# A change to a kernel

A Trainium2 kernel in raw Bass. Each change is traced through the code before it is run; then its result is given, and at the end why.

## The inputs

From the reference program:

~~~python
kernel_name = 'mk_prb_d1_jaxref_r8_84e0dd'
~~~

The reference program's inputs, by name, type and shape:

~~~text
L0_attn_x: float32 [4, 512, 256]
L0_attn_Wq: float32 [256, 256]
L0_attn_Wk: float32 [64, 256]
L0_attn_Wv: float32 [64, 256]
L0_attn_Wp: float32 [256, 256]
L0_ffn_gate_w: float32 [16, 256]
L0_ffn_w_gate_up: float32 [16, 256, 352]
L0_ffn_w_down: float32 [16, 176, 256]
L0_ffn_shared_gate_up: float32 [256, 704]
L0_ffn_shared_down: float32 [352, 256]
~~~

## The kernel

This version passes the check below.

~~~python
from contextlib import ExitStack
import numpy as np
import concourse.bass as bass
from concourse import mybir
F32 = mybir.dt.float32
F32R = mybir.dt.float32r
BF16 = mybir.dt.bfloat16
I32 = mybir.dt.int32
U32 = mybir.dt.uint32
ALU = mybir.AluOpType
ACT = mybir.ActivationFunctionType
AX = mybir.AxisListType.X
P = 128
NB, T, D = 4, 512, 256
NT = NB * T // P
NE, NI, NS = 16, 176, 352
HI = NI // 2
NTILE = 2 * NB * T // P + NE - 1
CW = 256 + 64 + 64 + NE
NEG = -3.0e38
YR = 4
EPS = 1e-5
SH = (128, 128, 96)
WHEN = {}
LAT = 230
def ready(*after):
    t = 0
    for tok in after:
        if isinstance(tok, list):
            t = max(t, ready(*tok))
        else:
            t = max(t, WHEN[tok[0].name, tok[1]])
    return t
class Lane:
    def __init__(self, sem):
        self.sem, self.n, self.ops, self.t = sem, 0, [], 0
    def do(self, fn, *after, ns=100):
        self.n += 1
        self.ops.append((after, fn, self.sem, 1))
        self.t = max(self.t, ready(*after)) + ns
        WHEN[self.sem.name, self.n] = self.t + LAT
        return (self.sem, self.n)
    def dma(self, fn, count, *after, ns=60, lat=2300):
        count.n += 16
        self.ops.append((after, fn, count.sem, 16))
        self.t = max(self.t, ready(*after)) + ns
        WHEN[count.sem.name, count.n] = self.t + lat
        return (count.sem, count.n)
    def wait(self, *after):
        self.ops.append((after, None, None, 0))
    def issue(self, eng):
        reached = {}
        for after, fn, sem, inc in self.ops:
            for tok in after:
                for s, v in tok if isinstance(tok, list) else [tok]:
                    if reached.get(s.name, 0) < v:
                        eng.wait_ge(s, v)
                        reached[s.name] = v
            if fn is not None:
                fn(eng).then_inc(sem, inc)
class Count:
    def __init__(self, sem):
        self.sem, self.n = sem, 0
def build(nc, a):
    WHEN.clear()
    with ExitStack() as ctx:
        def sb(name, shape, dt, where=ctx):
            return where.enter_context(nc.sbuf_tensor("t_" + name, shape, dt))
        def sem(name):
            return ctx.enter_context(nc.semaphore("s_" + name))
        def counts(name, n):
            return [Count(sem(f"{name}{i}")) for i in range(n)]
        pe, dve, act, pool, sp = (Lane(sem(n)) for n in ("pe", "dve", "act", "pool", "sp"))
        xn_d = nc.dram_tensor("xn_d", (NB * T, D), F32).ap()
        ps = ctx.enter_context(nc.psum_tensor("ps", [P, 8, 512], F32))
        free = [[] for _ in range(8)]
        wcat = sb("wcat", [P, 2, CW], F32)
        wp = sb("wp", [P, 2, D], F32)
        wsg = sb("wsg", [P, 2, 2 * NS], F32)
        wsd = sb("wsd", [P, 3, D], F32)
        idf = sb("idf", [P, P], F32)
        idb = sb("idb", [P, P], BF16)
        idr = sb("idr", [P, P], F32R)
        cmask = sb("cmask", [P, P], BF16)
        tri = sb("tri", [P, P], BF16)
        oneb = sb("oneb", [P, P], BF16)
        cosv = sb("cosv", [P, 4, 16], F32)
        sinv = sb("sinv", [P, 4, 16], F32)
        iota = sb("iota", [P, P], F32)
        iof = sb("iof", [P, 64], F32)
        tri16 = sb("tri16", [P, NE, NE], F32)
        posc = sb("posc", [P, NTILE], F32)
        tokc = sb("tokc", [P, 2 * NT], F32)
        xnT = sb("xnT", [P, 2, NB * T], F32)
        vaug = sb("vaug", [P, NT, 4, 32], F32)
        att = sb("att", [P, NT, D], F32)
        stt = sb("stt", [P, NT, 6], F32)
        mv = sb("mv", [P, NT, 2], F32)
        ve = sb("ve", [P, NT], F32)
        sd = sb("sd", [P, NT], F32)
        r0 = sb("r0", [P, NT], F32)
        r1 = sb("r1", [P, NT], F32)
        rs = sb("rs", [P, NT], F32)
        lg = sb("lg", [P, NT, NE], F32)
        m8 = sb("m8", [P, NT, 8], F32)
        i8 = sb("i8", [P, NT, 8], U32)
        ef = sb("ef", [P, 2, NT], F32)
        zz = sb("zz", [P, NT], F32)
        rz = sb("rz", [P, NT], F32)
        e2 = sb("e2", [P, NT], F32)
        ne = sb("ne", [P, NE], F32)
        nt = sb("nt", [P, NE], F32)
        off = sb("off", [P, NE], F32)
        cend = sb("cend", [P, NE], F32)
        phf = sb("phf", [P, 2 * NT], F32)
        plf = sb("plf", [P, 2 * NT], F32)
        tokv = sb("tokv", [P, 2 * NT], F32)
        wv = sb("wv", [P, 2, NT], F32)
        gw = sb("gw", [P, 2 * NTILE], F32)
        gidx = sb("gidx", [P, NTILE], U32)
        sidx = sb("sidx", [P, NTILE], U32)
        es = sb("es", [1, NTILE], F32)
        eo = sb("eo", [1, 2, NTILE], I32)
        oT = sb("oT", [P, 2, 512], F32)
        rd = sb("rd", [P, 2, 4, 4], F32)
        mhl = sb("mhl", [P, 2, 4, 8], F32R)
        nm = sb("nm", [P, 2, 4, 4], F32)
        mT = sb("mT", [8, 2, 512], F32)
        rope = ExitStack()
        t1 = sb("t1", [P, 2, 20, 16], F32, rope)
        t2 = sb("t2", [P, 2, 20, 16], F32, rope)
        rq = sb("rq", [P, 2, 20, 16], F32, rope)
        rope.close()
        A1 = sb("A1", [P, 2, NT, NE], F32)
        Ab = sb("Ab", [P, NT, NE], BF16)
        lz = sb("lz", [P, NT, NE], F32)
        pe_ = sb("pe_", [P, NT, NE], F32)
        pq = sb("pq", [P, 2, NT, NE], F32)
        gt = sb("gt", [P, NE, NE], F32)
        early = ExitStack()
        ec = sb("ec", [1, NTILE, NE], F32, early)
        early.close()
        ohp = sb("ohp", [P, 4, P], F32)
        oht = sb("oht", [P, 4, 2 * NTILE], F32)
        ph = sb("ph", [P, 2 * NT], U32)
        pl = sb("pl", [P, 2 * NT], U32)
        posu = sb("posu", [P, 2 * NT], U32)
        posf = sb("posf", [P, 2, NT], F32)
        sg = sb("sg", [P, 2, NS], F32)
        hh = sb("hh", [P, 2, NS], F32)
        hT = sb("hT", [P, 2, 3, P], F32)
        xr = sb("xr", [P, 2, D], F32)
        aT = sb("aT", [P, 2, 2, P], F32)
        fo = sb("fo", [P, 2, D], F32)
        inner = ExitStack()
        qst = sb("qst", [P, 8, 16, 64], F32R, inner)
        kst = sb("kst", [P, 8, 4, 64], F32R, inner)
        xb = sb("xb", [P, 2, 4, D], F32, inner)
        xn = sb("xn", [P, 4, D], F32, inner)
        sq = sb("sq", [P, 3, P], F32, inner)
        QS = sb("QS", [P, 3, 4, 512], F32R, inner)
        KS = sb("KS", [P, 3, 512], F32R, inner)
        PT = sb("PT", [P, 3, 4, 512], F32, inner)
        inner.close()
        wgu = sb("wgu", [P, NE, 2, 2 * NI], F32)
        wdn = sb("wdn", [HI, NE, 2, D], F32)
        XG = 4
        xg = sb("xg", [P, XG, D], F32)
        xgT = sb("xgT", [P, 2, 2, P], F32)
        yo = sb("yo", [P, YR, D], F32)
        c_x = counts("x", 4)
        c_w = Count(sem("w"))
        c_k = Count(sem("k"))
        c_l = Count(sem("l"))
        c_z = Count(sem("z"))
        c_s = Count(sem("s"))
        x_v = a["x"].rearrange("(b i p) d -> b p i d", i=4, p=P)
        ld_x = [None] * 4
        def load_x(b, *after):
            ld_x[b] = sp.dma(lambda e: e.dma_start(xb[:, b % 2, :, :], x_v[b]), c_x[b], *after)
        load_x(0)
        w_ok = sp.dma(lambda e: e.dma_start(wcat[:], a["wcat"].rearrange("(k p) n -> p k n", p=P)), c_w)
        id_ok = sp.dma(lambda e: e.dma_start(idf[:], a["idf"]), c_l)
        load_x(1)
        for t, n in ((cosv, "cosv"), (sinv, "sinv"), (sq, "sq"), (iof, "iof"), (tri16, "tri16"), (posc, "posc"), (tokc, "tokc")):
            k_ok = sp.dma(lambda e, t=t, n=n: e.dma_start(t[:], a[n]), c_k)
        sp.dma(lambda e: e.dma_start(wp[:], a["wpT"].rearrange("(k p) n -> p k n", p=P)), c_s)
        sp.dma(lambda e: e.dma_start(wsg[:], a["wsg"].rearrange("(k p) n -> p k n", p=P)), c_s)
        sp.dma(lambda e: e.dma_start(wsd[:, 0:2, :], a["wsd"][0:256, :].rearrange("(k p) n -> p k n", p=P)), c_s)
        s_ok = sp.dma(lambda e: e.dma_start(wsd[0:96, 2, :], a["wsd"][256:NS, :]), c_s)
        dve.do(lambda e: e.tensor_copy(idb[:], idf[:]), id_ok)
        idr_ok = dve.do(lambda e: e.tensor_copy(idr[:], idf[:]), id_ok)
        for n, t in enumerate((cmask, tri, iota)):
            sq_ok = dve.do(lambda e, n=n, t=t: e.tensor_copy(t[:], sq[:, n, :]), k_ok)
        v_one = pool.do(lambda e: e.memset(vaug[:, :, :, 16:32], 1.0))
        b_one = pool.do(lambda e: e.memset(oneb[:], 1.0))
        k_one = [dve.do(lambda e, s=s: e.memset(KS[64:66, s, :].bitcast(F32), 1.0)) for s in range(3)]
        ring = [0, 1, 4, 5, 7]
        def take(bank=None):
            return bank if bank is not None else min(ring, key=lambda k: ready(free[k]))
        def at(after, bank=None):
            return lambda: max(ready(*after), ready(free[bank]) if bank is not None else
                               min(ready(free[k]) for k in ring))
        def blocked(cond, then):
            return lambda: None if cond() else then()
        def order(chains, until):
            live = [[g, next(g, "end")] for g in chains]
            need = [c for c, u in zip(live, until) if u]
            while any(c[1] != "end" for c in need):
                best = None
                for c in live:
                    t = None if c[1] == "end" else c[1]()
                    if t is not None:
                        t = max(t, pe.t + 80)
                        if best is None or t < best[0]:
                            best = (t, c)
                best[1][1] = next(best[1][0], "end")
        c_xn = counts("xn", NB)
        xn_ok = [None] * NT
        xn_wr = [None] * NB
        xT_ok = [None] * NT
        xn_read = [None] * NB
        q_read = [None] * 16
        k_read = [None] * 16
        rot_free = [None, None]
        qk_ok = [None] * NT
        v_ok = [None] * NT
        lg_ok = [None] * NT
        rq_free = [[], []]
        n_ok = [None] * NB
        def stats(b):
            s = slice(4 * b, 4 * b + 4)
            for j in range(4):
                st = dve.do(lambda e, j=j: e.bn_stats(out=stt[:, 4 * b + j, :], in_=xb[:, b % 2, j, :]), ld_x[b])
            for j in range(4):
                ag = dve.do(lambda e, j=j: e.bn_aggr(out=mv[:, 4 * b + j, :], in_=stt[:, 4 * b + j, :]), st)
            v = dve.do(lambda e: e.tensor_scalar(ve[:, s], mv[:, s, 1], EPS, None, ALU.add), ag)
            q = act.do(lambda e: e.activation(sd[:, s], ve[:, s], ACT.Sqrt), v)
            c = dve.do(lambda e: e.reciprocal(r0[:, s], sd[:, s]), q)
            c = dve.do(lambda e: e.tensor_tensor(r1[:, s], r0[:, s], r0[:, s], ALU.mult), c)
            c = dve.do(lambda e: e.tensor_tensor(r1[:, s], r1[:, s], ve[:, s], ALU.mult), c)
            c = dve.do(lambda e: e.tensor_scalar(r1[:, s], r1[:, s], -0.5, 1.5, ALU.mult, ALU.add), c)
            n_ok[b] = dve.do(lambda e: e.tensor_tensor(rs[:, s], r1[:, s], r0[:, s], ALU.mult), c)
        def norm(b):
            prior = [xn_wr[b - 1], xn_read[b - 1]] if b >= 1 else []
            for j in range(4):
                i = 4 * b + j
                xn_ok[i] = dve.do(lambda e, j=j, i=i: e.tensor_scalar(
                    xn[:, j, :], xb[:, b % 2, j, :], mv[:, i, 0:1], rs[:, i:i + 1], ALU.subtract, ALU.mult),
                    n_ok[b], *prior, ns=323)
            xn_wr[b] = sp.dma(lambda e: e.dma_start(
                xn_d.rearrange("(b i p) d -> b p i d", i=4, p=P)[b], xn[:]), c_xn[b], xn_ok[4 * b + 3])
        def turn(pair, bank):
            b, j = pair // 2, 2 * (pair % 2)
            for n in range(4):
                last = pe.do(lambda e, n=n: e.transpose(
                    ps[:, bank, n * P:(n + 1) * P],
                    xn[:, j + n % 2, (n // 2) * P:(n // 2 + 1) * P], idf[:]),
                    id_ok, xn_ok[2 * pair + 1], free[bank], ns=107)
            xn_read[b] = last
            c0 = 2 * pair * P
            ok = act.do(lambda e: e.copy(xnT[:, :, c0:c0 + 2 * P],
                                         ps[:, bank, :].rearrange("p (k t) -> p k t", k=2)), last, ns=478)
            free[bank] = [ok]
            xT_ok[2 * pair] = xT_ok[2 * pair + 1] = ok
        def project(i, bank):
            for k in range(2):
                mm = pe.do(lambda e, k=k: e.matmul(ps[:, bank, 0:CW], xnT[:, k, i * P:(i + 1) * P], wcat[:, k, :],
                                                   start=k == 0, stop=k == 1), w_ok, xT_ok[i], free[bank], ns=667)
            qk = ps[:, bank, 0:320].rearrange("p (h d) -> p h d", d=16)
            s, z = i % 2, i % 8
            cs = cosv[:, i % 4, :].unsqueeze(1).broadcast_to([P, 20, 16])
            dve.do(lambda e: e.tensor_tensor(t1[:, s], qk, cs, ALU.mult), mm, k_ok, ns=402)
            for o in range(2):
                sn = sinv[:, i % 4, 8 * o:8 * o + 8].unsqueeze(1).broadcast_to([P, 20, 8])
                d = dve.do(lambda e, o=o, sn=sn: e.tensor_tensor(
                    t2[:, s, :, 8 * o:8 * o + 8], qk[:, :, 8 - 8 * o:16 - 8 * o], sn, ALU.mult), mm, ns=235)
            v_ok[i] = act.do(lambda e: e.copy(
                vaug[:, i, :, 0:16], ps[:, bank, 320:384].rearrange("p (h d) -> p h d", d=16)), d)
            lg_ok[i] = act.do(lambda e: e.copy(lg[:, i, :], ps[:, bank, 384:CW]), d)
            free[bank] = [d, lg_ok[i]]
            old = [q_read[4 * (i // 4 - 2) + 3], k_read[4 * (i // 4 - 2) + 3]] if i >= 8 else []
            c = dve.do(lambda e: e.tensor_tensor(rq[:, s], t1[:, s], t2[:, s], ALU.add), d, rq_free[s], ns=402)
            qq = qst[:, z].rearrange("p h (r d) -> p h r d", d=16)
            q2 = rq[:, s, 0:16, :].unsqueeze(2).broadcast_to([P, 16, 2, 16])
            h1 = act.do(lambda e: e.copy(qq[:, :, 0:4:2, :], q2), c, *old, ns=520)
            kk = kst[:, z].rearrange("p h (r d) -> p h r d", d=16)
            h2 = act.do(lambda e: e.copy(
                kk[:, :, 0:4:3, :], rq[:, s, 16:20, :].unsqueeze(2).broadcast_to([P, 4, 2, 16])), c, *old, ns=200)
            pool.do(lambda e: e.tensor_tensor(qq[:, :, 1:4:2, :], q2, qq[:, :, 0:4:2, :].bitcast(F32),
                                              ALU.subtract), h1, ns=1225)
            qk_ok[i] = pool.do(lambda e: e.tensor_tensor(
                kk[:, :, 1:3, :], rq[:, s, 16:20, :].unsqueeze(2).broadcast_to([P, 4, 2, 16]),
                kk[:, :, 0:1, :].bitcast(F32).broadcast_to([P, 4, 2, 16]), ALU.subtract), h2, ns=417)
            rq_free[s] = [qk_ok[i]]
        def batch(b, banks):
            if b >= 1:
                yield blocked(lambda: xn_read[b - 1] is None or n_ok[b] is None, lambda: dve.t)
                norm(b)
            for p in range(2):
                bank = banks[p] if banks else None
                yield at([xn_ok[4 * b + 2 * p + 1]], bank)
                turn(2 * b + p, take(bank))
            for j in range(4):
                bank = banks[2 + j] if banks else None
                if b >= 2:
                    yield blocked(lambda: k_read[4 * (b - 2) + 3] is None, lambda: 0)
                yield at([xT_ok[4 * b + j]], bank)
                project(4 * b + j, take(bank))
        c_m = counts("m", 3)
        c_mt = [None] * 16
        st_read = [None] * 16
        pt_free = [[], [], []]
        npt = [0]
        o_ok = [None] * 16
        att_ok = [None] * 16
        mT_free = [[], []]
        dups, nm_ok = {}, {}
        def turn_qk(u):
            b, g, r = u // 4, u % 4, u % 3
            yield blocked(lambda: qk_ok[4 * b + 3] is None or (u >= 3 and st_read[u - 3] is None), lambda: 0)
            prior = [st_read[u - 3]] if u >= 3 else []
            got = []
            for hp in range(2):
                yield at([qk_ok[4 * b + 3]])
                bk = take()
                for tb in range(4):
                    z = (4 * b + tb) % 8
                    h = 4 * g + 2 * hp
                    src = qst[:, z, h:h + 2, :].rearrange("p h r -> p (h r)")
                    last = pe.do(lambda e, src=src, tb=tb, bk=bk: e.transpose(
                        ps[:, bk, tb * P:(tb + 1) * P].bitcast(F32R), src, idr[:]),
                        qk_ok[4 * b + tb], idr_ok, free[bk], ns=55)
                if hp == 1:
                    q_read[u] = last
                c1 = act.do(lambda e, hp=hp, bk=bk: e.copy(QS[0:64, r, 2 * hp, :], ps[0:64, bk, :]),
                            last, *prior, ns=478)
                c2 = dve.do(lambda e, hp=hp, bk=bk: e.tensor_copy(QS[0:64, r, 2 * hp + 1, :], ps[64:128, bk, :]),
                            last, *prior, ns=598)
                free[bk] = [c1, c2]
                got += [c1, c2]
            yield at([qk_ok[4 * b + 3]])
            bk = take()
            for tb in range(4):
                z = (4 * b + tb) % 8
                last = pe.do(lambda e, tb=tb, z=z, bk=bk: e.transpose(
                    ps[0:64, bk, tb * P:(tb + 1) * P].bitcast(F32R), kst[:, z, g, :], idr[:]), free[bk], ns=55)
            k_read[u] = last
            c1 = act.do(lambda e, bk=bk: e.copy(KS[0:64, r, :], ps[0:64, bk, :]), last, *prior, ns=478)
            free[bk] = [c1]
            dups[u] = got + [c1]
        def scores(u):
            r, w = u % 3, u % 2
            yield blocked(lambda: u not in dups or (u >= 2 and c_mt[u - 2] is None), lambda: 0)
            for tb in range(4):
                n = (tb + 1) * P
                per = 4 // (tb + 1) if tb < 2 else 1
                for h0 in range(0, 4, per):
                    yield at(dups[u])
                    bank = take()
                    view = ps[:, bank, 0:per * n].rearrange("p (j n) -> p j n", n=n)
                    mk = cmask[:].unsqueeze(1).broadcast_to([P, per, P])
                    pe.do(lambda e, view=view, mk=mk, n=n: e.matmul(
                        view[:, :, n - P:n], idb[:], mk, start=True, stop=True, skip_group_check=True),
                        sq_ok, free[bank], ns=max(per * 55, 107))
                    for j in range(per):
                        mm = pe.do(lambda e, j=j, h0=h0, tb=tb, n=n, bank=bank: e.matmul(
                            ps[:, bank, j * n:(j + 1) * n], QS[0:64, r, h0 + j, tb * P:(tb + 1) * P], KS[0:64, r, 0:n],
                            start=False, stop=True, skip_group_check=True), dups[u], ns=max(n / 2.4, 107))
                    d = dve.do(lambda e, view=view, tb=tb, h0=h0, per=per: e.tensor_reduce(
                        out=nm[:, w, tb, h0:h0 + per], in_=view, axis=AX, op=ALU.max, negate=True), mm,
                        ns=60 + per * n)
                    free[bank] = [d]
            mr = mhl[:, w]
            c = dve.do(lambda e: e.tensor_copy(mr[:, :, 0:4], nm[:, w]), d)
            c = dve.do(lambda e: e.tensor_tensor(mr[:, :, 4:8], nm[:, w], mr[:, :, 0:4].bitcast(F32), ALU.subtract), c)
            nm_ok[u] = c
        def shift(u):
            r, w = u % 3, u % 2
            yield blocked(lambda: u not in nm_ok, lambda: 0)
            c = nm_ok[u]
            yield at([c])
            bk = take()
            for tb in range(4):
                last = pe.do(lambda e, tb=tb, bk=bk: e.transpose(
                    ps[0:8, bk, tb * P:(tb + 1) * P].bitcast(F32R), mhl[:, w, tb, :], idr[:]), c, free[bk], ns=55)
            c = dve.do(lambda e, bk=bk: e.tensor_copy(mT[:, w, :], ps[0:8, bk, :]), last, mT_free[w], ns=598)
            free[bk] = [c]
            for half in range(2):
                c_mt[u] = sp.dma(lambda e, half=half: e.dma_start(
                    QS[64 + half:65 + half, r, :, :].bitcast(F32),
                    mT[4 * half:4 * half + 4, w, :]), c_m[r], c)
            mT_free[w] = [c_mt[u]]
        sel, chunk = {}, {}
        nw = [0]
        def attend(u):
            r = u % 3
            yield blocked(lambda: c_mt[u] is None, lambda: 0)
            for sb_ in range(4):
                n = 512 - sb_ * P
                chunk[u, sb_] = cs = npt[0] % 3
                yield blocked(lambda: nw[0] < npt[0] - 2, lambda: 0)
                npt[0] += 1
                nh = (1, 1, 2, 4)[sb_]
                for h0 in range(0, 4, nh):
                    yield at([c_mt[u]])
                    bk = take()
                    for j in range(nh):
                        mm = pe.do(lambda e, j=j, bk=bk, n=n, sb_=sb_, h0=h0: e.matmul(
                            ps[:, bk, j * n:(j + 1) * n], KS[0:66, r, sb_ * P:(sb_ + 1) * P],
                            QS[0:66, r, h0 + j, sb_ * P:512], start=True, stop=True),
                            free[bk], c_mt[u], k_one[r], ns=max(n / 2.4, 107))
                    ex = act.do(lambda e, bk=bk, cs=cs, h0=h0, nh=nh, n=n: e.activation(
                        PT[:, cs, h0:h0 + nh, 0:n], ps[:, bk, 0:nh * n].rearrange("p (h n) -> p h n", n=n),
                        ACT.Exp, scale=0.25), mm, pt_free[cs], ns=60 + nh * n * 0.83)
                    free[bk] = [ex]
                sel[u, sb_] = pool.do(lambda e, cs=cs: e.affine_select(
                    out=PT[:, cs, :, 0:P], in_=PT[:, cs, :, 0:P], pattern=[[0, 4], [1, P]],
                    compare_op=ALU.is_ge, fill=0.0, base=0, channel_multiplier=-1), ex, ns=594)
            st_read[u] = mm
        def weigh(u):
            b, g = u // 4, u % 4
            yield blocked(lambda: u >= 2 and att_ok[u - 2] is None, lambda: 0)
            for sb_ in range(4):
                yield blocked(lambda: (u, sb_) not in sel, lambda: 0)
                yield at([sel[u, sb_]], 6)
                n0 = sb_ * P
                cs = chunk[u, sb_]
                for h in range(4):
                    mm = pe.do(lambda e, h=h, n0=n0, cs=cs, sb_=sb_: e.matmul(
                        ps[32 * h:32 * h + 32, 6, n0:512], vaug[:, 4 * b + sb_, g, :], PT[:, cs, h, 0:512 - n0],
                        start=sb_ == 0, stop=sb_ == 3), sel[u, sb_], v_one, v_ok[4 * b + sb_], free[6],
                        ns=(512 - n0) * 5 / 3 / 4 + 20)
                pt_free[cs] = [mm]
                nw[0] += 1
            o_ok[u] = act.do(lambda e: e.copy(oT[:, u % 2, :], ps[:, 6, :]), mm, ns=478)
            free[6] = [o_ok[u]]
        def settle(u):
            b, g, w = u // 4, u % 4, u % 2
            yield blocked(lambda: o_ok[u] is None, lambda: 0)
            yield at([o_ok[u]])
            bk = take()
            for tb in range(4):
                last = pe.do(lambda e, tb=tb: e.transpose(
                    ps[:, bk, tb * P:(tb + 1) * P], oT[:, w, tb * P:(tb + 1) * P], idf[:]), o_ok[u], free[bk], ns=107)
            v = ps[:, bk, :].rearrange("p (t h d) -> p t h d", h=4, d=32)
            c = dve.do(lambda e: e.reciprocal(rd[:, w], v[:, :, :, 16]), last, ns=165)
            c = dve.do(lambda e: e.tensor_tensor(
                att[:, 4 * b:4 * b + 4, 64 * g:64 * g + 64].rearrange("p t (h d) -> p t h d", d=16),
                v[:, :, :, 0:16], rd[:, w].unsqueeze(3).broadcast_to([P, 4, 4, 16]), ALU.mult), c, ns=335)
            free[bk] = [c]
            att_ok[u] = c
        g_ok = []
        p_ok = []
        e_ok = []
        def route():
            yield blocked(lambda: qk_ok[NT - 1] is None, lambda: dve.t)
            dve.wait(qk_ok[NT - 1], qk_ok[NT - 2])
            for i in range(NT):
                c = dve.do(lambda e, i=i: e.max(out=m8[:, i, :], in_=lg[:, i, :]), lg_ok[i])
            for i in range(NT):
                c = dve.do(lambda e, i=i: e.max_index(out=i8[:, i, :], in_max=m8[:, i, :], in_values=lg[:, i, :]), c)
            yield lambda: dve.t - 1000
            c1 = dve.do(lambda e: e.tensor_copy(ef[:, 0, :], i8[:, :, 0]), c)
            c1 = dve.do(lambda e: e.tensor_copy(ef[:, 1, :], i8[:, :, 1]), c)
            io16 = iof[:, 0:NE].unsqueeze(1).broadcast_to([P, NT, NE])
            for s in range(2):
                c = dve.do(lambda e, s=s: e.tensor_tensor(
                    A1[:, s], io16, ef[:, s, :].unsqueeze(2).broadcast_to([P, NT, NE]), ALU.is_equal), c1, k_ok)
            ab = dve.do(lambda e: e.tensor_tensor(Ab[:], A1[:, 0], A1[:, 1], ALU.add), c)
            yield lambda: dve.t - 1000
            c = dve.do(lambda e: e.tensor_tensor(
                lz[:], lg[:], m8[:, :, 0:1].broadcast_to([P, NT, NE]), ALU.subtract), c1)
            c3 = dve.do(lambda e: e.tensor_tensor(e2[:], m8[:, :, 1], m8[:, :, 0], ALU.subtract), c)
            x1 = act.do(lambda e: e.activation(lz[:], lz[:], ACT.Exp), c3)
            x2 = act.do(lambda e: e.activation(e2[:], e2[:], ACT.Exp), c3)
            c = dve.do(lambda e: e.tensor_reduce(out=zz[:], in_=lz[:], axis=AX, op=ALU.add), x1)
            c = dve.do(lambda e: e.reciprocal(rz[:], zz[:]), c)
            dve.do(lambda e: e.tensor_copy(wv[:, 0, :], rz[:]), c)
            w_ok2 = dve.do(lambda e: e.tensor_tensor(wv[:, 1, :], e2[:], rz[:], ALU.mult), c, x2)
            yield at([ab])
            rb = take()
            cb = min((k for k in ring if k != rb), key=lambda k: ready(free[k]))
            pe.do(lambda e: e.matmul(ps[:, rb, 0:256], tri[:], Ab[:].rearrange("p i e -> p (i e)"),
                                     start=True, stop=True, skip_group_check=True), ab, sq_ok, free[rb])
            for i in range(NT - 1):
                n = NT - 1 - i
                rr = pe.do(lambda e, i=i, n=n: e.matmul(
                    ps[:, rb, 16 * (i + 1):256].rearrange("p (i e) -> p i e", e=NE), oneb[:],
                    Ab[:, i:i + 1, :].broadcast_to([P, n, NE]), start=False, stop=True,
                    skip_group_check=True), b_one)
            for i in range(NT):
                nn = pe.do(lambda e, i=i: e.matmul(ps[:, cb, 0:NE], oneb[:], Ab[:, i, :],
                                                   start=i == 0, stop=i == NT - 1), free[cb])
            c = dve.do(lambda e: e.tensor_copy(ne[:], ps[:, cb, 0:NE]), nn)
            free[cb] = [c]
            c = dve.do(lambda e: e.tensor_tensor(
                gt[:], ne[:].unsqueeze(2).broadcast_to([P, NE, NE]),
                iof[:, 48:64].unsqueeze(1).broadcast_to([P, NE, NE]), ALU.is_gt), c)
            c = dve.do(lambda e: e.tensor_reduce(out=nt[:], in_=gt[:], axis=AX, op=ALU.add), c)
            c = dve.do(lambda e: e.tensor_tensor(
                gt[:], tri16[:], nt[:].unsqueeze(1).broadcast_to([P, NE, NE]), ALU.mult), c)
            c = dve.do(lambda e: e.tensor_reduce(out=off[:], in_=gt[:], axis=AX, op=ALU.add), c)
            co = dve.do(lambda e: e.tensor_tensor(cend[:], off[:], nt[:], ALU.add), c)
            c = dve.do(lambda e: e.scalar_tensor_tensor(
                out=pe_[:], in0=off[:].unsqueeze(1).broadcast_to([P, NT, NE]), scalar=128.0,
                in1=ps[:, rb, 0:256].rearrange("p (i e) -> p i e", e=NE), op0=ALU.mult, op1=ALU.add), rr, c)
            free[rb] = [c]
            for s in range(2):
                c2 = dve.do(lambda e, s=s: e.tensor_tensor(pq[:, s], A1[:, s], pe_[:], ALU.mult), c)
            for s in range(2):
                c = dve.do(lambda e, s=s: e.tensor_reduce(out=posf[:, s, :], in_=pq[:, s], axis=AX, op=ALU.add), c2)
            c = dve.do(lambda e: e.tensor_copy(posu[:], posf[:].rearrange("p s i -> p (s i)")), c)
            c1 = dve.do(lambda e: e.tensor_scalar(ph[:], posu[:], 7, None, ALU.logical_shift_right), c)
            c1 = dve.do(lambda e: e.tensor_scalar(pl[:], posu[:], 127, None, ALU.bitwise_and), c)
            c = dve.do(lambda e: e.tensor_copy(phf[:], ph[:]), c1)
            c = dve.do(lambda e: e.tensor_copy(plf[:], pl[:]), c1)
            yield lambda: dve.t - 1000
            k = dve.do(lambda e: e.tensor_tensor(
                ec[:], cend[0:1, :].unsqueeze(1).broadcast_to([1, NTILE, NE]),
                iof[0:1, 0:NTILE].unsqueeze(2).broadcast_to([1, NTILE, NE]), ALU.is_le), co)
            k = dve.do(lambda e: e.tensor_reduce(out=es[:], in_=ec[:], axis=AX, op=ALU.add), k)
            k = dve.do(lambda e: e.tensor_scalar(es[:], es[:], float(NE - 1), None, ALU.min), k)
            dve.do(lambda e: e.tensor_scalar(eo[:, 0, :], es[:], float(4 * NI), None, ALU.mult), k)
            e_ok.append(dve.do(lambda e: e.tensor_scalar(eo[:, 1, :], es[:], float(2 * D), None, ALU.mult), k))
            yield lambda: dve.t - 1000
            c4 = dve.do(lambda e: e.tensor_scalar(ph[:], posu[:], YR * P - 1, None, ALU.bitwise_and), c)
            c = dve.do(lambda e: e.tensor_copy(tokv[:], ph[:]), c4)
            c = dve.do(lambda e: e.tensor_tensor(tokv[:], tokc[:], tokv[:], ALU.subtract), c)
            used = [[], [], [], []]
            wf = wv[:].rearrange("p s i -> p (s i)")
            for n0 in range(0, 2 * NT, 2):
                yield lambda: dve.t - 1000
                d = []
                for n in (n0, n0 + 1):
                    w = n % 4
                    dve.do(lambda e, n=n, w=w: e.tensor_scalar(
                        ohp[:, w, :], iota[:], plf[:, n:n + 1], None, ALU.is_equal), c, sq_ok, used[w])
                    dve.do(lambda e, n=n, w=w: e.tensor_scalar(
                        oht[:, w, 0:NTILE], iota[:, 0:NTILE], phf[:, n:n + 1], tokv[:, n:n + 1],
                        ALU.is_equal, ALU.mult))
                    d.append(dve.do(lambda e, n=n, w=w: e.tensor_scalar(
                        oht[:, w, NTILE:], iota[:, 0:NTILE], phf[:, n:n + 1], wf[:, n:n + 1],
                        ALU.is_equal, ALU.mult), w_ok2))
                yield at(d)
                bank = take()
                for n in (n0, n0 + 1):
                    w = n % 4
                    mm = pe.do(lambda e, n=n, w=w, bank=bank: e.matmul(
                        ps[:, bank, 0:2 * NTILE], ohp[:, w, :], oht[:, w, :], start=n % 2 == 0, stop=n % 2 == 1,
                        skip_group_check=True), d[n % 2], free[bank], ns=157)
                    used[w] = [mm]
                if n0 == 0:
                    g1 = dve.do(lambda e, bank=bank: e.tensor_copy(gw[:], ps[:, bank, 0:2 * NTILE]), mm)
                else:
                    g1 = dve.do(lambda e, bank=bank: e.tensor_tensor(
                        gw[:], ps[:, bank, 0:2 * NTILE], gw[:], ALU.add), mm, g1)
                free[bank] = [g1]
            gf = gw[:, 0:NTILE]
            c = dve.do(lambda e: e.tensor_tensor(gf, gf, posc[:], ALU.add), g1)
            p_ok.append(dve.do(lambda e: e.tensor_copy(sidx[:], gf), c))
            g_ok.append(dve.do(lambda e: e.tensor_scalar(gidx[:], sidx[:], NB * T - 1, None, ALU.bitwise_and), p_ok[-1]))
        c_xr = counts("xr", 2)
        c_o = counts("o", 2)
        xr_free = [[], []]
        hh_free = [[], []]
        hT_free = [[], []]
        aT_free = [[], []]
        o_wr = [None] * NT
        def shared(i, ga, gb, hb, ab, smooth):
            w = i % 2
            yield blocked(lambda: att_ok[4 * (i // 4) + 3] is None, lambda: 0)
            ld = sp.dma(lambda e: e.dma_start(xr[:, w, :], a["x"][i * P:(i + 1) * P, :]), c_xr[w], xr_free[w])
            for half, bank in ((0, ga), (1, gb)):
                for k in range(2):
                    yield at([s_ok], bank)
                    mm = pe.do(lambda e, k=k, half=half, bank=bank: e.matmul(
                        ps[:, bank, 0:NS], xnT[:, k, i * P:(i + 1) * P], wsg[:, k, half * NS:(half + 1) * NS],
                        start=k == 0, stop=k == 1), s_ok, free[bank], ns=587)
                    if k == 1:
                        free[bank] = [mm]
            if smooth:
                si = act.do(lambda e: e.activation(sg[:, w, :], ps[:, ga, 0:NS], ACT.Tanh, scale=0.5),
                            mm, hh_free[w], ns=344)
                m1 = dve.do(lambda e: e.scalar_tensor_tensor(
                    out=sg[:, w, :], in0=sg[:, w, :], scalar=1.0, in1=ps[:, ga, 0:NS], op0=ALU.add, op1=ALU.mult),
                    si, ns=435)
                mu = dve.do(lambda e: e.scalar_tensor_tensor(
                    out=hh[:, w, :], in0=ps[:, gb, 0:NS], scalar=0.5, in1=sg[:, w, :],
                    op0=ALU.mult, op1=ALU.mult), m1, hh_free[w], ns=435)
            else:
                m1 = si = act.do(lambda e: e.activation(sg[:, w, :], ps[:, ga, 0:NS], ACT.Silu), mm, hh_free[w], ns=344)
                mu = dve.do(lambda e: e.tensor_tensor(hh[:, w, :], sg[:, w, :], ps[:, gb, 0:NS], ALU.mult),
                            si, hh_free[w], ns=435)
            free[ga], free[gb] = [m1], [mu]
            yield at([mu], hb)
            for k, n in enumerate(SH):
                last = pe.do(lambda e, k=k, n=n: e.transpose(
                    ps[0:n, hb, k * P:(k + 1) * P], hh[:, w, 128 * k:128 * k + n], idf[:]), mu, free[hb], ns=107)
            hh_free[w] = [last]
            c1 = act.do(lambda e: e.copy(hT[:, w, 0:2, :], ps[:, hb, 0:256].rearrange("p (k t) -> p k t", t=P)),
                        last, hT_free[w], ns=264)
            c1 = act.do(lambda e: e.copy(hT[0:96, w, 2, :], ps[0:96, hb, 256:384]), last, ns=158)
            free[hb] = [c1]
            yield at([att_ok[4 * (i // 4) + 3]], ab)
            for k in range(2):
                last = pe.do(lambda e, k=k: e.transpose(
                    ps[:, ab, k * P:(k + 1) * P], att[:, i, k * P:(k + 1) * P], idf[:]),
                    att_ok[4 * (i // 4) + 3], free[ab], ns=107)
            c2 = dve.do(lambda e: e.tensor_copy(aT[:, w], ps[:, ab, 0:256].rearrange("p (k t) -> p k t", t=P)),
                        last, aT_free[w], ns=331)
            for k, n in enumerate(SH):
                yield at([c1, c2], ab)
                pe.do(lambda e, k=k, n=n: e.matmul(
                    ps[:, ab, 256:512], hT[0:n, w, k, :], wsd[0:n, k, :], start=k == 0, stop=False), c1, c2, ns=427)
            for k in range(2):
                mm = pe.do(lambda e, k=k: e.matmul(ps[:, ab, 256:512], aT[:, w, k, :], wp[:, k, :],
                                                   start=False, stop=k == 1), ns=427)
            hT_free[w] = aT_free[w] = [mm]
            prior = [o_wr[i - 2]] if i >= 2 else [z_wr]
            c = dve.do(lambda e: e.tensor_tensor(fo[:, w, :], ps[:, ab, 256:512], xr[:, w, :], ALU.add),
                       mm, ld, *prior, ns=335)
            free[ab] = [c]
            xr_free[w] = [c]
            o_wr[i] = sp.dma(lambda e: e.dma_start(a["out"][i * P:(i + 1) * P, :], fo[:, w, :]), c_o[w], c)
        c_g = counts("g", XG)
        c_y = counts("y", YR)
        c_we = Count(sem("we"))
        xg_free = [[] for _ in range(XG)]
        gat = [None] * NTILE
        moe = [dict() for _ in range(NTILE)]
        y_wr = [None] * NTILE
        w_exp = []
        def load_up(*after):
            for e_ in range(NE):
                sp.dma(lambda e, e_=e_: e.dma_start(
                    wgu[:, e_], a["wgu"][e_].rearrange("(k p) n -> p k n", p=P)), c_we, *after)
        def load_down(*after):
            for e_ in range(NE):
                t = sp.dma(lambda e, e_=e_: e.dma_start(
                    wdn[:, e_], a["wdn"][e_].rearrange("(k p) n -> p k n", p=HI)), c_we, *after)
            w_exp.append(t)
        def gather(n):
            s = n % XG
            gat[n] = pool.dma(lambda e, n=n: e.indirect_dma_start(
                out=xg[:, s, :], out_offset=None, in_=xn_d,
                in_offset=bass.IndirectOffsetOnAxis(ap=gidx[:, n:n + 1], axis=0)), c_g[s], g_ok, xn_wr, xg_free[s])
        def moe_in(n):
            w, bank = n % 2, 2 + n % 2
            for k in range(2):
                last = pe.do(lambda e, k=k: e.transpose(
                    ps[:, bank, k * P:(k + 1) * P], xg[:, n % XG, k * P:(k + 1) * P], idf[:]), gat[n], free[bank])
            xg_free[n % XG] = [last]
            c = act.do(lambda e: e.copy(xgT[:, w], ps[:, bank, 0:256].rearrange("p (k t) -> p k t", t=P)), last)
            free[bank] = [c]
            moe[n]["x"] = c
        up_at = {}
        def up_load(e, n):
            return e.value_load(eo[0:1, 0, n:n + 1], min_val=0, max_val=(NE - 1) * 4 * NI)
        def moe_up(n):
            w, bank = n % 2, n % 2
            cell = {}
            def first(e):
                cell["v"] = up_at.pop(n) if n else up_load(e, n)
                return mul(e, 0)
            def mul(e, k):
                r = wgu[:].rearrange("p e k n -> p (e k n)")[:, bass.ds(cell["v"] + k * 2 * NI, 2 * NI)]
                return e.matmul(ps[:, bank, 0:2 * NI], xgT[:, w, k, :], r, start=k == 0, stop=k == 1)
            pe.do(first, e_ok, w_exp, moe[n]["x"], free[bank])
            def second(e):
                if n + 1 < NTILE:
                    up_at[n + 1] = up_load(e, n + 1)
                return mul(e, 1)
            mm = pe.do(second)
            si = act.do(lambda e: e.activation(sg[:, w, 0:NI], ps[:, bank, 0:NI], ACT.Silu), mm)
            mu = dve.do(lambda e: e.tensor_tensor(hh[:, w, 0:NI], sg[:, w, 0:NI], ps[:, bank, NI:2 * NI], ALU.mult), si)
            free[bank] = [mu]
            moe[n]["h"] = mu
        def moe_turn(n):
            w, bank = n % 2, 4 + n % 2
            for k in range(2):
                last = pe.do(lambda e, k=k: e.transpose(
                    ps[0:HI, bank, k * P:(k + 1) * P], hh[:, w, HI * k:HI * k + HI], idf[:]), moe[n]["h"], free[bank])
            c = dve.do(lambda e: e.tensor_copy(
                hT[0:HI, w, 0:2, :], ps[0:HI, bank, 0:256].rearrange("p (k t) -> p k t", t=P)), last)
            free[bank] = [c]
            moe[n]["t"] = c
        down_at = {}
        def down_load(e, n):
            return e.value_load(eo[0:1, 1, n:n + 1], min_val=0, max_val=(NE - 1) * 2 * D)
        def moe_down(n):
            w, bank, s = n % 2, 6 + n % 2, n % YR
            cell = {}
            def first(e):
                cell["v"] = down_at.pop(n) if n else down_load(e, n)
                return mul(e, 0)
            def second(e):
                if n + 1 < NTILE:
                    down_at[n + 1] = down_load(e, n + 1)
                return mul(e, 1)
            def mul(e, k):
                r = wdn[:].rearrange("p e k n -> p (e k n)")[:, bass.ds(cell["v"] + k * D, D)]
                return e.matmul(ps[:, bank, 0:D], hT[0:HI, w, k, :], r, start=k == 0, stop=k == 1)
            pe.do(first, moe[n]["t"], free[bank])
            mm = pe.do(second)
            prior = [y_wr[n - YR]] if n >= YR else []
            c = dve.do(lambda e: e.tensor_scalar(
                yo[:, s, :], ps[:, bank, 0:D], gw[:, NTILE + n:NTILE + n + 1], None, ALU.mult), mm, *prior)
            free[bank] = [c]
            moe[n]["y"] = c
        def scatter(n):
            s = n % YR
            before = [] if n else [z_wr, o_wr[NT - 1], o_wr[NT - 2]]
            y_wr[n] = pool.dma(lambda e: e.indirect_dma_start(
                out=a["out"], out_offset=bass.IndirectOffsetOnAxis(ap=sidx[:, n:n + 1], axis=0),
                in_=yo[:, s, :], in_offset=None, compute_op=ALU.add), c_y[s], p_ok, moe[n]["y"], before)
        def chain(*gens):
            for g in gens:
                yield from g
        zero_ok = pool.do(lambda e: e.memset(fo[:, 0, :], 0.0))
        z_wr = sp.dma(lambda e: e.dma_start(
            a["out"][NB * T:, :].rearrange("(i p) d -> p i d", p=P),
            fo[:, 0:1, :].broadcast_to([P, NT + YR, D])), c_z, zero_ok)
        def front():
            yield from batch(0, [7, 6, 4, 5, 0, 1])
            yield from batch(1, None)
            load_x(3, xn_ok[7])
            yield lambda: dve.t
            stats(2)
            yield lambda: dve.t
            stats(3)
            yield from batch(2, None)
            yield from batch(3, None)
        def shifts():
            for u in range(16):
                yield from shift(u)
            yield lambda: ready(c_mt[15])
            sp.wait(q_read[15], k_read[15], xn_ok[15], c_mt[15])
            load_up()
        EARLY = 11
        stats(0)
        norm(0)
        load_x(2, xn_ok[3])
        stats(1)
        order([chain(*[attend(u) for u in range(16)]), chain(*[weigh(u) for u in range(16)]),
               chain(*[settle(u) for u in range(16)]), shifts(), route(),
               chain(*[scores(u) for u in range(16)]), chain(*[turn_qk(u) for u in range(16)]), front(),
               chain(*[shared(i, 2, 3, 2, 3, True) for i in range(EARLY)])], [1] * 9)
        over = [st_read[15], q_read[15], k_read[15], *pt_free[0], *pt_free[1], *pt_free[2], xn_wr[3]]
        for lane in (sp, pool, act, dve):
            lane.wait(over)
        load_down()
        for n in range(XG):
            gather(n)
        late = [shared(i, 2 * (i % 2), 2 * (i % 2) + 1, 4 + i % 2, 6 + i % 2, False) for i in range(EARLY, NT)]
        order([chain(*late[0::2]), chain(*late[1::2])], [1, 1])
        moe_in(0)
        moe_in(1)
        for n in range(NTILE + 1):
            if n >= 1:
                moe_turn(n - 1)
            if n < NTILE:
                moe_up(n)
            if n >= 1:
                moe_down(n - 1)
                scatter(n - 1)
            if n + 2 < NTILE:
                moe_in(n + 2)
                if n + XG < NTILE:
                    gather(n + XG)
        c_f = Count(sem("f"))
        done = pool.dma(lambda e: e.dma_start(
            a["out"][0:NB * T, :].rearrange("(p i) d -> p i d", p=P),
            a["out"][NB * T:2 * NB * T, :].rearrange("(p i) d -> p i d", p=P), accum_op=ALU.add,
            max_dma_last_dim=8192), c_f, y_wr[-YR:])
        sp.wait(done)
        block = ctx.enter_context(nc.Block())
        block.sync(lambda e: sp.issue(e))
        block.gpsimd(lambda e: pool.issue(e))
        block.scalar(lambda e: act.issue(e))
        block.vector(lambda e: dve.issue(e))
        block.tensor(lambda e: pe.issue(e))
def constants():
    half = 8
    inv = (np.float32(1.0) / np.float32(10000.0) ** (np.arange(half, dtype=np.float32) / np.float32(half)))
    ang = np.arange(T, dtype=np.float32)[:, None] * inv.astype(np.float32)[None, :]
    cos, sin = np.cos(ang).astype(np.float32), np.sin(ang).astype(np.float32)
    cosv = np.concatenate([cos, cos], 1).reshape(4, P, 16).transpose(1, 0, 2)
    sinv = np.concatenate([-sin, sin], 1).reshape(4, P, 16).transpose(1, 0, 2)
    r = np.arange(P)
    iof = np.concatenate([np.arange(48), np.arange(16) * 128]).astype(np.float32)
    e = np.arange(NE)
    return {
        "idf": np.eye(P, dtype=np.float32),
        "sq": np.stack([np.where(r[None, :] > r[:, None], NEG, 0.0), r[:, None] < r[None, :],
                        np.broadcast_to(r, (P, P))], axis=1).astype(np.float32),
        "iof": np.broadcast_to(iof, (P, 64)).astype(np.float32),
        "tri16": np.broadcast_to((e[None, :] < e[:, None]), (P, NE, NE)).astype(np.float32),
        "posc": (r[:, None] + np.arange(NTILE) % YR * P + 2 * NB * T).astype(np.float32),
        "tokc": (r[:, None] + np.arange(2 * NT) * P - 2 * NB * T).astype(np.float32),
        "cosv": cosv,
        "sinv": sinv,
    }
def kernel(L0_attn_x, L0_attn_Wq, L0_attn_Wk, L0_attn_Wv, L0_attn_Wp, L0_ffn_gate_w, L0_ffn_w_gate_up,
           L0_ffn_w_down, L0_ffn_shared_gate_up, L0_ffn_shared_down):
    import concourse.bacc as bacc
    from concourse.bass_utils import run_bass_kernel_spmd
    f = np.asarray
    arrays = {
        "x": f(L0_attn_x).reshape(NB * T, D),
        "wcat": np.concatenate([f(L0_attn_Wq).T, f(L0_attn_Wk).T, f(L0_attn_Wv).T, f(L0_ffn_gate_w).T], axis=1),
        "wpT": f(L0_attn_Wp).T,
        "wgu": f(L0_ffn_w_gate_up),
        "wdn": f(L0_ffn_w_down),
        "wsg": f(L0_ffn_shared_gate_up),
        "wsd": f(L0_ffn_shared_down),
        **constants(),
    }
    nc = bacc.Bacc("TRN2", target_bir_lowering=False, num_devices=1)
    ins, aps = {}, {}
    for n, v in arrays.items():
        v = np.ascontiguousarray(v)
        ins["in_" + n] = v
        aps[n] = nc.dram_tensor("in_" + n, v.shape, mybir.dt.from_np(v.dtype), kind="ExternalInput").ap()
    aps["out"] = nc.dram_tensor("out_0", (2 * NB * T + YR * P, D), F32, kind="ExternalOutput").ap()
    build(nc, aps)
    r = run_bass_kernel_spmd(nc, [ins], core_ids=[0])
    return r.results[0]["out_0"][:NB * T].reshape(NB, T, D)
~~~

## The check

Each version is built for the chip and then run in the instruction-level simulator with its race detector on. The run must end, and the outputs must be finite and agree with the reference within bounds. A version can fail by a data race, a semaphore race, a deadlock, NaN or inf, wrong values, a read of memory that it has not written, or a refusal by the build. The simulator fills memory that was never written with NaN and refuses most reads of bytes that still belong to an earlier tile. The race detector takes semaphore waits and drains, with what follows from them, as order. Queue order serves between TensorE's matmuls and transposes, except in the row-tile case below; on another engine it does not order a compute instruction's write after an earlier compute instruction's read, whatever the distance. It also counts as data races, when nothing orders them, two engines on one PSUM bank and 32-partition quadrant, reads included; two matmuls from different row tiles of one tiling mode into one bank and quadrant; and two Pool instructions in which different Q7 cores both read or both write the same 16 partitions, the cores being counted from each operand's start partition. A wait on an engine's compute instruction covers its earlier compute instructions. Most reads of SBUF or PSUM bytes last written under another tensor's name are refused, padding included.

## Change 1, to the kernel above

~~~diff
--- before.py
+++ after.py
@@ -169,6 +169,7 @@
         xgT = sb("xgT", [P, 2, 2, P], F32)
         yo = sb("yo", [P, YR, D], F32)
         c_x = counts("x", 4)
+        c_t = Count(sem("t"))
         c_w = Count(sem("w"))
         c_k = Count(sem("k"))
         c_l = Count(sem("l"))
@@ -181,20 +182,21 @@
         load_x(0)
         w_ok = sp.dma(lambda e: e.dma_start(wcat[:], a["wcat"].rearrange("(k p) n -> p k n", p=P)), c_w)
         id_ok = sp.dma(lambda e: e.dma_start(idf[:], a["idf"]), c_l)
-        load_x(1)
         for t, n in ((cosv, "cosv"), (sinv, "sinv"), (sq, "sq"), (iof, "iof"), (tri16, "tri16"), (posc, "posc"), (tokc, "tokc")):
             k_ok = sp.dma(lambda e, t=t, n=n: e.dma_start(t[:], a[n]), c_k)
+        load_x(1)
+        xt = PT[:, 2].rearrange("p h n -> p (h n)").rearrange("p (b i d) -> p b i d", b=2, d=D)
+        for b in (2, 3):
+            ld_t = sp.dma(lambda e, b=b: e.dma_start(xt[:, b - 2], x_v[b]), c_t)
         sp.dma(lambda e: e.dma_start(wp[:], a["wpT"].rearrange("(k p) n -> p k n", p=P)), c_s)
         sp.dma(lambda e: e.dma_start(wsg[:], a["wsg"].rearrange("(k p) n -> p k n", p=P)), c_s)
         sp.dma(lambda e: e.dma_start(wsd[:, 0:2, :], a["wsd"][0:256, :].rearrange("(k p) n -> p k n", p=P)), c_s)
         s_ok = sp.dma(lambda e: e.dma_start(wsd[0:96, 2, :], a["wsd"][256:NS, :]), c_s)
         dve.do(lambda e: e.tensor_copy(idb[:], idf[:]), id_ok)
         idr_ok = dve.do(lambda e: e.tensor_copy(idr[:], idf[:]), id_ok)
-        for n, t in enumerate((cmask, tri, iota)):
-            sq_ok = dve.do(lambda e, n=n, t=t: e.tensor_copy(t[:], sq[:, n, :]), k_ok)
         v_one = pool.do(lambda e: e.memset(vaug[:, :, :, 16:32], 1.0))
         b_one = pool.do(lambda e: e.memset(oneb[:], 1.0))
-        k_one = [dve.do(lambda e, s=s: e.memset(KS[64:66, s, :].bitcast(F32), 1.0)) for s in range(3)]
+        sq_ok = []
         ring = [0, 1, 4, 5, 7]
         def take(bank=None):
             return bank if bank is not None else min(ring, key=lambda k: ready(free[k]))
@@ -228,10 +230,12 @@
         lg_ok = [None] * NT
         rq_free = [[], []]
         n_ok = [None] * NB
+        def x_in(b, j):
+            return xb[:, b, j, :] if b < 2 else xt[:, b - 2, j, :]
         def stats(b):
             s = slice(4 * b, 4 * b + 4)
             for j in range(4):
-                st = dve.do(lambda e, j=j: e.bn_stats(out=stt[:, 4 * b + j, :], in_=xb[:, b % 2, j, :]), ld_x[b])
+                st = dve.do(lambda e, j=j: e.bn_stats(out=stt[:, 4 * b + j, :], in_=x_in(b, j)), ld_x[b] if b < 2 else ld_t)
             for j in range(4):
                 ag = dve.do(lambda e, j=j: e.bn_aggr(out=mv[:, 4 * b + j, :], in_=stt[:, 4 * b + j, :]), st)
             v = dve.do(lambda e: e.tensor_scalar(ve[:, s], mv[:, s, 1], EPS, None, ALU.add), ag)
@@ -247,7 +251,7 @@
                 i = 4 * b + j
                 xn_ok[i] = dve.do(lambda e, j=j, i=i: e.tensor_scalar(
                     xn[:, j, :], xb[:, b % 2, j, :], mv[:, i, 0:1], rs[:, i:i + 1], ALU.subtract, ALU.mult),
-                    n_ok[b], *prior, ns=323)
+                    n_ok[b], ld_x[b], *prior, ns=323)
             xn_wr[b] = sp.dma(lambda e: e.dma_start(
                 xn_d.rearrange("(b i p) d -> b p i d", i=4, p=P)[b], xn[:]), c_xn[b], xn_ok[4 * b + 3])
         def turn(pair, bank):
@@ -725,10 +729,6 @@
             yield from batch(0, [7, 6, 4, 5, 0, 1])
             yield from batch(1, None)
             load_x(3, xn_ok[7])
-            yield lambda: dve.t
-            stats(2)
-            yield lambda: dve.t
-            stats(3)
             yield from batch(2, None)
             yield from batch(3, None)
         def shifts():
@@ -740,8 +740,13 @@
         EARLY = 11
         stats(0)
         norm(0)
+        k_one = [dve.do(lambda e, s=s: e.memset(KS[64:66, s, :].bitcast(F32), 1.0), ns=550) for s in range(3)]
+        for n, t in enumerate((cmask, tri, iota)):
+            sq_ok[:] = [dve.do(lambda e, n=n, t=t: e.tensor_copy(t[:], sq[:, n, :]), k_ok)]
         load_x(2, xn_ok[3])
-        stats(1)
+        for b in (1, 2, 3):
+            stats(b)
+        pt_free[2] = [n_ok[3]]
         order([chain(*[attend(u) for u in range(16)]), chain(*[weigh(u) for u in range(16)]),
                chain(*[settle(u) for u in range(16)]), shifts(), route(),
                chain(*[scores(u) for u in range(16)]), chain(*[turn_qk(u) for u in range(16)]), front(),
~~~

### Trace

1. Diff, in order.
 - Hunk 1: new semaphore `c_t` ("s_t").
 - Hunk 2: `load_x(1)` moves behind the seven constant loads. `xt` is a view of `PT[:, 2]`, and two DMAs on `c_t` fill it with x batches 2 and 3. The `cmask`/`tri`/`iota` copies and the `KS` memsets leave this place; `sq_ok` becomes an empty list.
 - Hunk 3: `x_in(b, j)` selects `xb` or `xt`; `bn_stats` reads through it and waits for `ld_x[b]` or `ld_t`.
 - Hunk 4: `norm` also waits for `ld_x[b]`.
 - Hunk 5: `stats(2)` and `stats(3)` leave `front`.
 - Hunk 6: the memsets and the three copies now follow `norm(0)`; `stats(1..3)` follow `load_x(2, ...)`; `pt_free[2] = [n_ok[3]]`.

2. Shape of `xt`. `PT[:, 2]` is [128, 4, 512], so 2048 elements per partition. Split with b=2 and d=256, i becomes 4. `xt[:, b - 2]` is [128, 4, 256], the shape of `x_v[b]`. Indices 0 and 1 receive batches 2 and 3, and `x_in` reads `xt[:, b - 2, j, :]`, a [128, 256] SBUF operand as before. Data and indices agree.

3. Do those bytes belong to another tensor? Offsets from the start of `inner`, per partition: qst 0-32768, kst to 40960, xb to 49152, xn to 53248, sq to 54784, QS to 79360, KS to 85504, PT to 110080. After the close, wgu ends at 45056, wdn at 77824, xg at 81920, xgT at 83968, yo at 88064. PT slot 2 is 101888-110080, which none of them touches. The DMA writes it under the name `PT`, and every later access is also `PT`. There is no foreign byte.

4. Is the new read ordered after both DMAs? `c_t` counts 16 and then 32, and `ld_t` is left holding (s_t, 32). `stats(2)` and `stats(3)` evaluate it after the loop. The Trainium skill's DMA page says that with two DMAs in flight on one semaphore an intermediate value does not show which has landed. Here the only value waited for is the full 32, the sum of the only two increments, so both have landed.

5. Who next writes slot 2? `attend(0)` takes chunks cs=0, 1, 2 for `sb_` 0, 1, 2. On the third, `pt_free[2]` is [n_ok[3]], and both exponentials (nh=2, h0=0 and 2) carry `pt_free[cs]`. Could `weigh` have replaced it too early? It assigns `pt_free[cs] = [mm]` only after consuming that same chunk, which requires `sel` from the finished trip. `n_ok[3]` is a VectorE token issued after all eight `bn_stats` reads of `xt`; a wait on it covers those earlier instructions, and they in turn waited for the DMA. Write after read and write after DMA write both hold. The Pool `affine_select` follows `ex`. For cs=2 again at chunk 5, the guard is the `weigh` matmul of chunk 2, as usual.

6. With `stats(2)` gone from `xb`, is the `norm(2)` read still after its load? `stats` formerly carried that wait; now `norm` itself has `ld_x[b]`. `ld_x[2]` is set by `load_x(2, xn_ok[3])` before `order`. `ld_x[3]` is set in `front` after `batch(1)`, and `norm(3)` runs only in `batch(3)`, so it is never None. `norm(0)` and `norm(1)` find theirs set as well.

7. Do the reloads of `xb` wait for the earlier readers? Slot 0: readers `stats(0)` and `norm(0)` precede `xn_ok[3]` on VectorE. Slot 1: `stats(1)` is now issued before `norm(1)`, whose last token is `xn_ok[7]`; `load_x(3, xn_ok[7])` evaluates it after `batch(1)` has set it. Both reloads are covered.

8. `sq_ok` as a list: `ready` recurses into lists, and `issue` iterates `tok if isinstance(tok, list)`. The list is filled by `sq_ok[:] =` before `order`, so no consumer sees it empty. It ends with the `iota` token, and one wait covers `cmask`, `tri` and, earlier on the same engine, `idb`. PE consumers in `scores` and `route` pass `sq_ok`; the `ohp` write in `route`, which reads `iota`, does too. Every copy waits for `k_ok`, all 112 of `c_k`.

9. `k_one` is a name of `build` that `attend` reads only when run inside `order`, after its assignment. The memsets keep partitions 64-65 of `KS`, disjoint from the ScalarE copies to 0-63, and `attend` passes `k_one[r]`. Only order and an `ns` estimate changed.

10. `load_up` overwrites qst, kst and xb slot 0. `sp.wait(q_read[15], k_read[15], xn_ok[15], c_mt[15])` still covers `norm(2)` and the moved stats. `load_down` overwrites `sq`; the moved copies precede `xn_ok[15]` on VectorE, and sp has already waited for that token. This closes as well.

11. Could the new order deadlock? sp issues x0, wcat, idf, constants, x1, the two `xt` loads and shared weights without waits, then `z_wr` after a Pool memset, then `xn_wr[0]` and `load_x(2)` after `xn_ok[3]`. VectorE reaches `xn_ok[3]` needing only `id_ok`, x0 and a ScalarE Sqrt. `stats(1)` to `stats(3)` need loads issued before any such wait, and ScalarE runs sqrt 0..3 ahead of any PSUM copy. Every token passed was created by an earlier emission, so emission order is a valid topological order.

12. Does a different schedule from `order` expose a missing wait? The estimates change, so bank choices may differ. Each `take()` and its `free[bank]` update lie in one generator step, and users wait on `free[bank]`. For t1: the add of project i+1 waits on its own `d`, a VectorE count above the add of project i, before project i+2 writes. `rd` and `nm` close by the same kind of VectorE count. For `mhl`, the VectorE write at u+2 follows a PE token later than the transposes of u, since `scores` is blocked on `c_mt[u - 2]`. No reliance on the old interleaving appears.

13. Same-engine hazards in the three consecutive stats: slices of stt, mv, ve, sd, r0, r1 and rs are disjoint per b, and each chain carries its own tokens. The in-place r1 steps wait on the preceding one.

14. Weighing: no fault was found. The riskiest new access is staging x batches 2 and 3 in PT slot 2; its reads are closed by `ld_t` at 32 and its reuse by `pt_free[2] = [n_ok[3]]`. The second risk, the `norm` read of the reloaded `xb`, is closed by the added `ld_x[b]`. The forecast is a pass, with a small remainder for a schedule-dependent effect.

Verdict before the run: it passes the check (chance of passing: 92 in 100).

### Result

The version passed the check.

## Why change 1 passed

A near version failed with a data race:

~~~text
RaceCondition: Serialization hazard (Pool instruction with Q7 core 4 writing SBUF partitions 64-79 then Pool instruction with Q7 core 0 writing SBUF partitions 64-79): the earlier instruction is Pool instruction #6 and engine Pool is only synchronized with Pool instructions through #4 when the current instruction issues; two Q7 cores both reading, or both writing, the same 16 SBUF partitions at the same time can corrupt data and hang the Pool engine (seen on trn2 hardware). Make the Pool engine wait for the earlier instruction's completion before it issues the current one.
Earlier instruction:
[cut]
~~~

From that version to this one:

~~~diff
--- before.py
+++ after.py
@@ -197,5 +197,4 @@
         v_one = pool.do(lambda e: e.memset(vaug[:, :, :, 16:32], 1.0))
         b_one = pool.do(lambda e: e.memset(oneb[:], 1.0))
-        k_one = [pool.do(lambda e, s=s: e.memset(KS[64:66, s, :].bitcast(F32), 1.0)) for s in range(3)]
         sq_ok = []
         ring = [0, 1, 4, 5, 7]
@@ -742,4 +741,5 @@
         stats(0)
         norm(0)
+        k_one = [dve.do(lambda e, s=s: e.memset(KS[64:66, s, :].bitcast(F32), 1.0), ns=550) for s in range(3)]
         for n, t in enumerate((cmask, tri, iota)):
             sq_ok[:] = [dve.do(lambda e, n=n, t=t: e.tensor_copy(t[:], sq[:, n, :]), k_ok)]
~~~

Two places could have broken.

The new one is the staging of x batches 2 and 3 in `PT[:, 2]`. Both loads add to `c_t`, and `ld_t` asks for their full 32 before `bn_stats` reads. `pt_free[2] = [n_ok[3]]` then holds the first exponentials into that slot behind all eight reads. After `stats(2)` leaves `front`, `norm(2)` is ordered after its reload by the added `ld_x[b]`.

The other is the moved `k_one` line. The near version ran it as `pool.do(...)` on `KS[64:66, ...]`, directly after the memsets of `vaug` and `oneb`, with no wait. By the check's rule, the Q7 cores count from the operand's start partition: core 4 writes partitions 64-79 for a memset starting at 0, core 0 for one starting at 64. The message names no tensors; the pair is likely the `oneb` memset (Pool instruction #6), then the first `KS` memset. The Trainium skill's GPSIMD page says consecutive Pool instructions are no barrier between cores.

This version issues the memsets with `dve.do`, as the starting kernel did, so no Q7 core takes part. The printed Pool compute operands that remain start at partition 0.

On a chip. No chip run of this version is shown, and a pass in the simulator leaves that open.

The trace in hindsight. The forecast was right. Steps 4 to 6 decided the staging: 32 on `c_t`, `pt_free[2] = [n_ok[3]]` for reuse, and `ld_x[b]` for `norm`. Step 9 closed `k_one` through `k_one[r]`, with only its place and `ns` changed; the memsets therefore stay on VectorE, which is what the near version lacked.

Recounted: the offsets of step 3 (PT slot 2 at 101888-110080, `yo` ending at 88064), eight reads, and 112 on `c_k` all agree. 

The result settles step 14's remaining doubt about a schedule-dependent effect for the simulator's check only. No step rested on left-out lines.

To carry over. When a small memset with a start partition other than 0 is moved between engines, check whether it lands on Pool beside an unwaited instruction whose other Q7 cores write the same 16 partitions. When a buffer is borrowed for staging, check that its first later writer waits for the last staged read.
